# A change to a kernel

A Trainium2 kernel in Tile for eight cores. Each change is traced through the code before it is run; then its result is given, and at the end why.

## The inputs

From the reference program:

~~~python
kernel_name = 'mk_seq_preln_d1_jaxref_r4_85541d'
_drawn_inputs = setup_float32
def setup_float32(seed: int=0):
    np.random.seed(seed)
    _w = jnp.asarray
    def _L0_attn_setup():
        import jax, jax.numpy as jnp
        import numpy as np
        B, T, D, H = (64, 128, 256, 256)
        key = jax.random.key(0)
        k1, k2, k3 = jax.random.split(key, 3)
        scale = 0.02
        return {'x': jax.random.normal(k1, (B, T, D), dtype=jnp.float32), 'Wi': jax.random.normal(k2, (H, D), dtype=jnp.float32) * scale, 'bi': jnp.zeros((H,), dtype=jnp.float32), 'Wh': jax.random.normal(k3, (H, H), dtype=jnp.float32) * scale, 'bh': jnp.zeros((H,), dtype=jnp.float32)}
    _L0_attn_in = _L0_attn_setup()
    def _L0_ffn_setup():
        import jax, jax.numpy as jnp
        import numpy as np
        B, T, D = (4, 512, 256)
        H, DH, E, SEL = (8, 64, 5, 2)
        def _topk_mask(logits, k):
            _, idx = jax.lax.top_k(logits, k)
            return jnp.sum(jax.nn.one_hot(idx, logits.shape[-1], dtype=logits.dtype), axis=-2)
        key = jax.random.key(0)
        ks = jax.random.split(key, 7)
        s = 0.02
        x = jax.random.normal(ks[0], (B, T, D), dtype=jnp.float32)
        Wq = jax.random.normal(ks[1], (D, H * DH), dtype=jnp.float32) * s
        Wk = jax.random.normal(ks[2], (D, H * DH), dtype=jnp.float32) * s
        Ws = jax.random.normal(ks[3], (D, H * E), dtype=jnp.float32) * s
        Wd = jax.random.normal(ks[4], (D, H * E), dtype=jnp.float32) * s
        Wv = jax.random.normal(ks[5], (E, D, DH), dtype=jnp.float32) * s
        Wo = jax.random.normal(ks[6], (E, DH, D), dtype=jnp.float32) * s
        return {'x': x, 'Wq': Wq, 'Wk': Wk, 'Ws': Ws, 'Wd': Wd, 'Wv': Wv, 'Wo': Wo}
    _L0_ffn_in = _L0_ffn_setup()
    _d = {'L0_attn_x': _L0_attn_in['x'], 'L0_attn_Wi': _L0_attn_in['Wi'], 'L0_attn_bi': _L0_attn_in['bi'], 'L0_attn_Wh': _L0_attn_in['Wh'], 'L0_attn_bh': _L0_attn_in['bh'], 'L0_ffn_Wq': _L0_ffn_in['Wq'], 'L0_ffn_Wk': _L0_ffn_in['Wk'], 'L0_ffn_Ws': _L0_ffn_in['Ws'], 'L0_ffn_Wd': _L0_ffn_in['Wd'], 'L0_ffn_Wv': _L0_ffn_in['Wv'], 'L0_ffn_Wo': _L0_ffn_in['Wo']}
    _x0 = _d['L0_attn_x']
    _d['L0_attn_x'] = jax.random.normal(jax.random.fold_in(jax.random.key(0), 1), (2, 2048, 256), dtype=_x0.dtype)
    del _x0
    return _d
def setup_float32(seed=0):
    import zlib
    import numpy as np
    out = dict(_drawn_inputs(seed))
    spreads = {'L0_attn_bi': (0.0, 0.1), 'L0_attn_bh': (0.0, 0.1)}
    factors = {'L0_ffn_Wq': 8.0,
     'L0_ffn_Wk': 8.0,
     'L0_ffn_Ws': 7.448,
     'L0_ffn_Wd': 5.795,
     'L0_ffn_Wv': 2.752,
     'L0_ffn_Wo': 2.773}
    for name, (base, spread) in spreads.items():
        noise = np.random.default_rng([zlib.crc32(name.encode()), seed]).standard_normal(out[name].shape)
        drawn = base * np.exp(spread * noise) if base else spread * noise
        out[name] = jnp.asarray(drawn.astype(out[name].dtype))
    for name, factor in factors.items():
        out[name] = (out[name] * factor).astype(out[name].dtype)
    return out
def setup_inputs():
    return {k: jnp.asarray(v).astype(jnp.bfloat16) for k, v in setup_float32(0).items()}
~~~

## The kernel

This version passes the check below. Parts that the changes do not touch are left out, as marked.

~~~python
import ml_dtypes
import numpy as np
import concourse.bass as bass
from concourse import mybir
ACT = mybir.ActivationFunctionType
OP = mybir.AluOpType
AX = mybir.AxisListType
ET = mybir.EngineType
F32 = mybir.dt.float32
I32 = mybir.dt.int32
BF = mybir.dt.bfloat16
NH = 8
ROUNDS = 8
# ... lines 14 to 21 stand in the diff
RING = 14
def input_shard_spec():
    return {}
def exact_path(tc, ins, out):
    nc = tc.nc
    V, S, G, P = nc.vector, nc.scalar, nc.gpsimd, nc.tensor
    bf = ml_dtypes.bfloat16
    identf_d = nc.inline_tensor(np.eye(128, dtype=np.float32), name="fb_ident_f")
    identb_d = nc.inline_tensor(np.eye(128).astype(bf), name="fb_ident_b")
    xf = ins["L0_attn_x"][:, :, :].rearrange("b t d -> (b t) d")
    of = out[:, :, :].rearrange("b t d -> (b t) d")
# ... lines 33 to 36 left out
    ):
        identf = k.tile([128, 128], F32, name="f_identf")
        identb = k.tile([128, 128], BF, name="f_identb")
        nc.sync.dma_start(out=identf[:], in_=identf_d[:, :])
# ... lines 41 to 60 left out
        wo = k.tile([128, 3, 256], BF, name="f_wo")
        wof = ins["L0_ffn_Wo"][:, :, :].rearrange("e k d -> (e k) d")
        nc.sync.dma_start(out=wo[:, 0:2, :], in_=wof[0:256, :].rearrange("(a p) d -> p a d", p=128))
        nc.sync.dma_start(out=wo[0:64, 2, :], in_=wof[256:320, :])
# ... lines 65 to 67 left out
        with nc.allow_non_contiguous_dma("bias vectors"):
            for i, n in enumerate(("L0_attn_bi", "L0_attn_bh")):
                nc.sync.dma_start(out=bb[:, i, :], in_=ins[n][:].rearrange("(a p) -> p a", p=128))
        V.tensor_tensor(bias[:], bb[:, 0, :], bb[:, 1, :], OP.add)
        def layer_norm(dst, src):
# ... lines 73 to 77 left out
            S.activation(rs[:], mv[:, 1:2], ACT.Sqrt, bias=eps[:, 0:1])
            V.reciprocal(rs[:], rs[:])
            V.tensor_scalar(dst, src, mv[:, 0:1], rs[:, 0:1], OP.subtract, OP.mult)
        with tc.psum_pool(name="fp", bufs=1) as ps:
            for i, n in enumerate(("L0_attn_Wi", "L0_attn_Wh")):
# ... lines 83 to 85 left out
                for a in range(2):
                    for b in range(2):
                        P.transpose(m[:, b, a * 128:(a + 1) * 128], wb[:, a, b * 128:(b + 1) * 128], identb[:])
                V.tensor_copy(wT[:, i], m[:])
            with tc.For_i(0, 16, 1) as n:
                for b in range(2):
                    xt = t.tile([128, 256], BF, name="f_xt")
                    xv = ins["L0_attn_x"][b, :, :].rearrange("(n p) d -> n p d", p=128)
                    nc.sync.dma_start(out=xt[:], in_=xv[bass.ds(n, 1), :, :].squeeze(0))
# ... lines 95 to 97 left out
                    for a in range(2):
                        P.transpose(tr[:, a, :], xn[:, a * 128:(a + 1) * 128], identf[:])
# ... lines 100 to 102 left out
                    for mm in range(2):
                        for a in range(2):
                            P.matmul(xi[:, mm, :], wT[:, 0, a, mm * 128:(mm + 1) * 128], xT[:, a, :],
                                     start=a == 0, stop=a == 1)
                    for mm in range(2):
                        V.tensor_scalar(H[:, mm, b, bass.ds(n * 128, 128)], xi[:, mm, :], bias[:, mm:mm + 1], None,
                                        OP.add)
# ... lines 110 to 112 left out
            with tc.For_i(0, 256, 1) as i:
                xin = t.tile([128, 2, 2, 8], F32, name="f_xin")
                V.tensor_copy(xin[:], H[:, :, :, bass.ds(i * 8, 8)])
                for u in range(8):
                    r = ps.tile([128, 2, 2], F32, name="f_r")
                    for mm in range(2):
                        for j in range(2):
                            P.matmul(r[:, mm, :], wT[:, 1, j, mm * 128:(mm + 1) * 128], hc[:, j, :],
                                     start=j == 0, stop=j == 1)
                    V.tensor_tensor(hz[:], r[:], xin[:, :, :, u], OP.add)
                    S.activation(hc[:], hz[:], ACT.Tanh)
                    V.tensor_copy(xin[:, :, :, u], hc[:])
                V.tensor_copy(H[:, :, :, bass.ds(i * 8, 8)], xin[:])
            with tc.For_i(0, 16, 1) as n:
                for b in range(2):
                    xt = t.tile([128, 256], BF, name="f_xt")
                    xv = ins["L0_attn_x"][b, :, :].rearrange("(n p) d -> n p d", p=128)
                    nc.sync.dma_start(out=xt[:], in_=xv[bass.ds(n, 1), :, :].squeeze(0))
# ... lines 131 to 133 left out
                    for a in range(2):
                        P.transpose(tr[:, a, :], hs[:, a, :], identf[:])
                    x2 = t.tile([128, 256], F32, name="f_x2")
                    V.tensor_tensor(x2[:], tr[:].rearrange("p a b -> p (a b)"), xt[:], OP.add)
# ... lines 138 to 142 left out
                    for a in range(2):
                        P.transpose(tr2[:, a, :], xn[:, a * 128:(a + 1) * 128], identf[:])
# ... lines 145 to 148 left out
                    for p in range(4):
                        for which, dst in ((0, QT), (1, KT)):
                            m = ps.tile([128, 128], F32, name="f_xi")
                            c0 = which * 512 + p * 128
                            for a in range(2):
                                P.matmul(m[:], wq[:, a, c0:c0 + 128], xTb[:, a, :], start=a == 0, stop=a == 1)
                            V.tensor_copy(dst[:, p, bass.ds(n * 128 + b * 2048, 128)], m[:])
                    lg = ps.tile([128, 80], F32, name="f_m")
                    for a in range(2):
                        P.matmul(lg[:], xT[:, a, :], wg[:, a, :], start=a == 0, stop=a == 1)
                    gl = t.tile([128, 16, 5], F32, name="f_gl")
                    V.tensor_copy(gl[:].rearrange("p g e -> p (g e)"), lg[:])
                    cmp = t.tile([128, 16, 5, 5], F32, name="f_cmp")
                    V.memset(cmp[:], 0.0)
                    for e in range(5):
                        ge = gl[:, :, e:e + 1]
                        if e > 0:
                            V.tensor_tensor(cmp[:, :, e, 0:e], gl[:, :, 0:e], ge.to_broadcast([128, 16, e]), OP.is_ge)
                        if e < 4:
                            V.tensor_tensor(cmp[:, :, e, e + 1:5], gl[:, :, e + 1:5],
                                            ge.to_broadcast([128, 16, 4 - e]), OP.is_gt)
                    mk = t.tile([128, 16, 5], F32, name="f_mk")
                    V.tensor_reduce(mk[:], cmp[:], AX.X, OP.add)
# ... lines 172 to 175 left out
                    S.activation(sg[:], gl[:, 0:8, :], ACT.Tanh, scale=0.5)
                    V.tensor_scalar(sg[:], sg[:], 1.0, 0.5, OP.add, OP.mult)
# ... lines 178 to 181 left out
                    xvs = t.tile([128, 5, 64], F32, name="f_xvs")
# ... lines 183 to 193 left out
        ):
            with tc.For_i(0, 16, 1) as n:
                for b in range(2):
# ... lines 197 to 204 left out
                    for h in range(8):
# ... lines 206 to 226 left out
                        at = t.tile([128, 64], F32, name="f_at")
# ... lines 228 to 236 left out
                    gT = t.tile([128, 3, 128], BF, name="f_gT")
# ... lines 238 to 249 left out
def kernel(tc, ins, outs):
    nc = tc.nc
    x, out = ins["L0_attn_x"], outs[0]
    V, S, G, P = nc.vector, nc.scalar, nc.gpsimd, nc.tensor
# ... lines 254 to 261 left out
    ):
# ... lines 263 to 270 left out
        def misctile(shape, dt=F32):
            return miscp.tile(shape, dt, name="misc", tag="misc")
        def acctile(shape):
            return accp.tile(shape, F32, name="acc", tag="acc")
# ... lines 275 to 301 left out
        S.dma_start(out=identb[:], in_=identb_d[:, :])
        S.dma_start(out=wi[:], in_=ins["L0_attn_Wi"][:, :].rearrange("(a p) d -> p a d", p=128))
        S.dma_start(out=wh[:], in_=ins["L0_attn_Wh"][:, :].rearrange("(a p) d -> p a d", p=128))
        G.dma_start(out=b2[0:1, :], in_=ins["L0_attn_bi"][:].unsqueeze(0))
        G.dma_start(out=b2[1:2, :], in_=ins["L0_attn_bh"][:].unsqueeze(0))
        S.dma_start(out=wqk[:, :, 0:512], in_=ins["L0_ffn_Wq"][:, :].rearrange("(a p) d -> p a d", p=128))
        S.dma_start(out=wqk[:, :, 512:1024], in_=ins["L0_ffn_Wk"][:, :].rearrange("(a p) d -> p a d", p=128))
# ... lines 309 to 313 left out
        G.dma_start(out=wvg[:, :, 320:360], in_=ins["L0_ffn_Ws"][:, :].rearrange("(a p) d -> p a d", p=128))
        G.dma_start(out=wvg[:, :, 360:400], in_=ins["L0_ffn_Wd"][:, :].rearrange("(a p) d -> p a d", p=128))
        wo = w.tile([128, 3, 256], BF, name="wo")
        wof = ins["L0_ffn_Wo"][:, :, :].rearrange("e k d -> (e k) d")
        G.dma_start(out=wo[:, 0:2, :], in_=wof[0:256, :].rearrange("(a p) d -> p a d", p=128))
        G.dma_start(out=wo[0:64, 2, :], in_=wof[256:320, :])
# ... lines 320 to 337 left out
        identf = w.tile([128, 128], F32, name="identf")
# ... lines 339 to 352 left out
        wvc = w.tile([128, 2, 320], BF, name="wvc")
# ... lines 354 to 384 left out
        S.activation(rs1[:], mv[:, :, 1], ACT.Sqrt, bias=epsc[:, 0:1])
        S.activation(xf8[:], epsc[:], ACT.Tanh)
# ... lines 387 to 389 left out
        V.tensor_tensor(rs1[0:NH, 4:5], rs1[0:NH, 4:5], hf[:], OP.mult)
# ... lines 391 to 394 left out
        trs = [etile(b, [128, 2, 136]) for b in (4, 5, "M", "X")]
        V.tensor_scalar(xnh[:], xhalo[:], mv[0:NH, 4, 0:1], rs1[0:NH, 4:5], OP.subtract, OP.mult)
        def xhat_a(g):
            c0, c1 = COLS[g]
            V.tensor_scalar(xn[:, g, :], xo[:, g, :], mv[:, g, 0:1], rs1[:, g:g + 1], OP.subtract, OP.mult)
            tr = trs[g]
            for dk in range(2):
                o = 0
                if g == 0:
                    o = NH
                    P.transpose(tr[:, dk, 0:NH], xnh[:, dk * 128:(dk + 1) * 128], identf[0:NH, 0:NH])
                P.transpose(tr[:, dk, o:o + 128], xn[:, g, dk * 128:(dk + 1) * 128], identf[:])
            S.copy(xhi[:, :, c0:c1], tr[:, :, 0:c1 - c0])
# ... lines 408 to 412 left out
        def fill(g):
# ... lines 414 to 416 left out
            R.append(r)
            for i, xx in enumerate((xhi, xlo)):
                for mm in range(2):
                    ms = slice(mm * 128, (mm + 1) * 128)
                    if i == 0:
                        P.matmul(r[:, mm, 0:n], b2[:, ms], fl2[:, c0:c1], start=mm == 0, stop=False,
                                 skip_group_check=True)
                    for dk in range(2):
                        P.matmul(r[:, mm, 0:n], wiT[:, dk, ms], xx[:, dk, c0:c1], start=False,
                                 stop=i == 1 and dk == 1, skip_group_check=True)
# ... lines 427 to 430 left out
        def tanh_step(k, g):
# ... lines 432 to 435 left out
            if k == 1:
                S.activation(d[:, :, 1 + c0:1 + c1], r[:, :, 0:n], ACT.Tanh)
                return
            cur = hof(k)
            S.activation(cur[:, :, c0:c1], r[:, :, 0:n], ACT.Tanh)
# ... lines 441 to 443 left out
        def mm_step(k, g):
# ... lines 445 to 447 left out
            for mm in range(2):
                for j in range(2):
                    P.matmul(R[g][:, mm, 0:n], whT[:, j, mm * 128:(mm + 1) * 128], d[:, j, c0:c1],
                             start=False, stop=j == 1, skip_group_check=True)
# ... lines 452 to 474 left out
        for i in range(2):
            G.tensor_tensor(wsq[:], wqk[:, :, i * 512:(i + 1) * 512], wqk[:, :, i * 512:(i + 1) * 512], OP.mult)
            f = 256
            while f >= 1:
                dst = wsq[:, :, 0:f] if f > 1 else nsq[:, i, :].unsqueeze(2)
                G.tensor_tensor(dst, wsq[:, :, 0:f], wsq[:, :, f:2 * f], OP.add)
                f //= 2
        x2b = w.tile([128, 2, 512], BF, name="x2b")
# ... lines 483 to 487 left out
        xvb = w.tile([128, 4, 320], BF, name="xvb")
# ... lines 489 to 495 left out
        okw = w.tile([128, 1], F32, name="okw")
        nrm = [None]
        def norm0():
            nrm[0] = etile(5, [128, 4])
            P.matmul(nrm[0][:], onesf[:], nsq[:].rearrange("p a b -> p (a b)"), start=True, stop=True)
        norm_ops = [
            norm0,
            lambda: V.tensor_copy(nr[:], nrm[0][:]),
            lambda: V.tensor_tensor(nr[:, 0:2], nr[:, 0:4:2], nr[:, 1:4:2], OP.add),
            lambda: V.tensor_tensor(nr[:, 0:1], nr[:, 0:1], nr[:, 1:2], OP.mult),
            lambda: V.tensor_scalar(okw[:], nr[:, 0:1], QK_MAX * QK_MAX, None, OP.is_le),
            lambda: V.tensor_scalar(onesf[:], onesf[:], okw[:, 0:1], None, OP.mult),
        ]
        for k in range(2, ROUNDS):
            for g in range(4):
                tanh_step(k, g)
                if norm_ops and k >= 6 and g > 0:
                    norm_ops.pop(0)()
                if evq and g == 2:
                    center_ev(*evq.pop(0))
                mm_step(k, g)
                if pieces and g in (0, 2):
                    bank, a, part, lo, hi_, fin = pieces.pop(0)
# ... lines 519 to 521 left out
                    if fin:
                        evq.append((cm[0], a, part))
        q0, k0, stt = etile(4, [128, 512]), etile(5, [128, 512]), etile("M", [128, 4, 2])
        xvs = []
        lg = acctile([128, 4, 80])
        def logits(q):
            for dk in range(2):
                P.matmul(lg[:, q, :], x2f[:, dk, q * 128:(q + 1) * 128], wgc[:, dk, :],
                         start=dk == 0, stop=dk == 1)
        for g in range(4):
            c = slice(g * 128, g * 128 + 128)
            tanh_step(ROUNDS, g)
            hs = hof(ROUNDS)[:, :, NH + g * 128:NH + g * 128 + 128]
            V.tensor_tensor(x2b[:, :, c], xT[:, :, c], hs, OP.add)
            G.tensor_tensor(x2f[:, :, c], xT[:, :, c], hs, OP.add)
            for which, dst in ((0, q0), (1, k0)):
                for dk in range(2):
                    P.matmul(dst[:, c], wqkc[:, dk, which * 512:which * 512 + 128], x2b[:, dk, c],
                             start=dk == 0, stop=dk == 1)
# ... lines 541 to 552 stand in the diff
        for g in range(4):
            for dk in range(2):
                P.matmul(stt[:, g, 1:2], sq[:, dk, g * 128:g * 128 + 128], mean1[:], start=False,
                         stop=dk == 1, skip_group_check=True)
# ... lines 557 to 574 stand in the diff
            V.tensor_tensor(diag[:, h2 * 2:h2 * 2 + 2, :], identf[:].unsqueeze(1).to_broadcast([128, 2, 128]),
                            rst[:, h2 * 2:h2 * 2 + 2].unsqueeze(2).to_broadcast([128, 2, 128]), OP.mult)
        gl = [w.tile([128, 32, 5], F32, name=f"gl{i}") for i in range(2)]
        gls = w.tile([128, 4, 40], F32, name="gls")
        cmp = w.tile([128, 4, 32, 5], BF, name="cmp")
        c2 = w.tile([128, 2, 32, 5], BF, name="c2")
        rank = [w.tile([128, 32, 5], BF, name=f"rank{i}") for i in range(2)]
        rsth = w.tile([128, 4], F32, name="rsth")
        th = w.tile([128, 4, 40], F32, name="th")
        wv = w.tile([128, 4, 8, 5], BF, name="wv")
        mo_mask = w.tile([128, 4, 40], BF, name="mo_mask")
        def rank_ops(i):
            g_ = gl[i]
            def op(e, lo, hi_, cop):
                n = hi_ - lo
                dst = cmp[:, lo:hi_, :, e].rearrange("p a g -> p g a")
                src = g_[:, :, lo:hi_] if cop == OP.is_ge else g_[:, :, lo + 1:hi_ + 1]
                return lambda: V.tensor_tensor(dst, src, g_[:, :, e:e + 1].to_broadcast([128, 32, n]), cop)
            ops = [op(e, 0, e, OP.is_ge) for e in range(1, 5)] + [op(e, e, 4, OP.is_gt) for e in range(4)]
            ops.append(lambda: V.tensor_tensor(c2[:], cmp[:, 0:2], cmp[:, 2:4], OP.add))
            ops.append(lambda: V.tensor_tensor(rank[i][:], c2[:, 0], c2[:, 1], OP.add))
# ... lines 596 to 610 stand in the diff
                                   rank[0][:].rearrange("p (q g) e -> p q (g e)", q=4), 2.0, th[:],
                                   OP.is_lt, OP.mult)
        def gates_o():
            for f in rank_ops(1):
                f()
            V.tensor_scalar(mo_mask[:], rank[1][:].rearrange("p (q g) e -> p q (g e)", q=4), 2.0, None, OP.is_lt)
        def qk_mm(dst, which, p):
            for dk in range(2):
                P.matmul(dst, wqkc[:, dk, which * 512 + p * 128:which * 512 + p * 128 + 128], x2b[:, dk, :],
                         start=dk == 0, stop=dk == 1)
        for h2 in range(2):
            c = slice(h2 * 256, h2 * 256 + 256)
            bc = etile(h2, [128, 256])
# ... lines 624 to 635 stand in the diff
            c.__exit__(None, None, None)
        ew_cm.__exit__(None, None, None)
        sc_cms = [tc.psum_pool(name=f"sc{i}", bufs=1) for i in range(3)]
        scps = [c.__enter__() for c in sc_cms]
        nsc = [0]
        def sctile(i=None):
            if i is None:
                i = (0, 2)[nsc[0] % 2]
                nsc[0] += 1
            return scps[i].tile([128, 2, 512], F32, name=f"sc{i}", tag="sc")
# ... lines 646 to 649 left out
        t2_cm = tc.sbuf_pool(name="t2", bufs=2, reuse_waits="tile")
        t2 = t2_cm.__enter__()
# ... lines 652 to 655 left out
        oall = [w.tile([128, 8, n], BF, name=f"oall{i}") for i, n in enumerate((512, 256, 258))]
        krem = [[w.tile([128, 2, 512], BF, name=f"krem{i}_{j}") for j in range(3)] for i in range(2)]
        vrem = [[w.tile([128, 4, 4, 65], BF, name=f"vrem{i}_{j}") for j in range(3)] for i in range(2)]
        ofin = [w.tile([128, 2, 256], BF, name=f"ofin{i}") for i in range(2)]
        olast = w.tile([128, 258], BF, name="olast")
        G.memset(olast[:, 256:258], 1.0)
        with tc.collective(replica_groups=ALL8, sems=7,
                           shared_outs=[t[:] for t in kall + vall + oall]) as cc:
            def gather(i, dst, src):
                inc = cc.remote_dma_broadcast_einops(
                    dst[:], src, remote_sem=cc.sems[i], repeat="R p f -> S R p f" if i < 4 else "R p f -> S p R f")
# ... lines 667 to 672 left out
            tiles = [(p, ps, 0, half) for p in range(4) for ps in range(2) for half in range(2)]
            tiles += [(p, ps, j, half) for (p, ps) in chunks[:-1] for j in range(1, 4) for half in range(2)]
            tiles += [(3, 1, j, qt) for qt in ("a", "b") for j in range(1, 4)]
            prob = {}
            def qk(p, ps, j, half):
                kt_ = kown[:, p, :] if j == 0 else krem[p // 2][j - 1][:, p % 2, :]
                t = sctile()
                if half in ("a", "b"):
                    q0_ = ps * 256 + (128 if half == "b" else 0)
                    for kt in range(4):
                        for hh in range(2):
                            b = hh * 64
                            P.matmul(t[:, hh, kt * 128:(kt + 1) * 128], kt_[b:b + 64, kt * 128:(kt + 1) * 128],
                                     qT[b:b + 64, p, q0_:q0_ + 128], start=True, stop=True)
                for k2 in range(2 if half in (0, 1) else 0):
                    kt = half * 2 + k2
                    for hh in range(2):
                        b = hh * 64
                        P.matmul(t[:, hh, k2 * 256:(k2 + 1) * 256], kt_[b:b + 64, kt * 128:(kt + 1) * 128],
                                 qT[b:b + 64, p, ps * 256:(ps + 1) * 256], start=True, stop=True)
                pt = (opool if j == 0 else ppool).tile([128, 2, 512], BF, name="po" if j == 0 else "pt")
                S.activation(pt[:], t[:], ACT.Exp, scale=0.125)
                prob[(p, ps, j, half)] = pt
            wvx = {}
            def gv_expand(hh, q):
                t = t2.tile([128, 4, 5, 64], BF, name="wvx", bufs=6)
                G.tensor_copy(t[:], wv[:, q, hh * 4:hh * 4 + 4, :].unsqueeze(3).to_broadcast([128, 4, 5, 64]))
                wvx[(hh, q)] = t
            def gv_mul(hh, q, direct=False):
                pr = t2.tile([128, 4, 5, 64], BF, name="pr", bufs=4)
                xb = xvb[:, q, :].rearrange("p (e k) -> p e k", e=5).unsqueeze(1).to_broadcast([128, 4, 5, 64])
                wb = wv[:, q, hh * 4:hh * 4 + 4, :].unsqueeze(3).to_broadcast([128, 4, 5, 64])
                V.tensor_tensor(pr[:], xb, wb if direct else wvx[(hh, q)][:], OP.mult)
                wvx[(hh, q, "p")] = pr
            vps = {}
            def gv_sum(hh, q):
                if hh not in vps:
                    vps[hh] = sctile(1)
                pr = wvx[(hh, q, "p")]
                o = vps[hh][:, q // 2, (q % 2) * 256:(q % 2) * 256 + 256]
                first = (q // 2, hh) not in vps
                vps[(q // 2, hh)] = True
                for e in range(5):
                    P.matmul(o.rearrange("p (h k) -> p h k", h=4), identb[:], pr[:, :, e, :],
                             start=first and e == 0, stop=e == 4, skip_group_check=True)
            def gv_ev(hh, u, eng):
                dst = vown[hh][:, u * 2:u * 2 + 2, :, 0:64]
                src = vps[hh][:, u, :].rearrange("p (q h k) -> p q h k", q=2, h=4)
                (S.copy if eng is S else V.tensor_copy)(dst, src)
            Gs = [w.tile([128, 2, 320], F32, name=f"G{i}") for i in range(2)]
            oacc = {}
            npair = [0]
            accs = {}
            def pair(n):
                k = npair[0]
                npair[0] += 1
                if k < 3 or k % 2 == 0:
# ... lines 730 to 744 stand in the diff
                    parts = [(hh, pt[:, hh, kt * 128:(kt + 1) * 128], kt) for kt in range(4)]
                else:
# ... lines 747 to 752 stand in the diff
                                 stop=last and n >= len(parts) - 2, skip_group_check=True)
                if hh == 1:
                    prob.pop((p, ps, j, half))
                if last:
                    if j == 0:
                        t = w.tile([128, 4, 65], F32, name=f"oacc{p}{ps}")
                        oacc[(p, ps)] = t
                        V.tensor_copy(t[:], accs[0][0])
                        V.scalar_tensor_tensor(t[:], accs[0][1], 1e-30, t[:], OP.add, OP.add)
                    elif tail:
                        combine_tail(0 if half == "a" else 1)
                    else:
                        combine(p, ps)
            sched = []
            tails = {}
            def combine(p, ps):
                at = t2.tile([128, 4, 65], F32, name="at")
                V.tensor_tensor(at[:], accs[0][0], oacc[(p, ps)][:], OP.add)
                V.tensor_tensor(at[:], accs[0][1], at[:], OP.add)
                rc = t2.tile([128, 2, 2, 1], F32, name="rc")
                rcv = rc[:].rearrange("p a b c -> p (a b) c")
                V.reciprocal(rcv, at[:, :, 64:65])
                mo = t2.tile([128, 2, 2, 5], F32, name="mo")
                mk = mo_mask[:, ps * 2:ps * 2 + 2, p * 10:p * 10 + 10].rearrange("p q (h e) -> p h q e", h=2)
                V.tensor_tensor(mo[:], mk, rc[:].to_broadcast([128, 2, 2, 5]), OP.mult)
                T = t2.tile([128, 4, 5, 64], BF, name="T")
                Tv = T[:].rearrange("p (h q) e k -> p h (q e k)", h=2)
                gv = Gs[ps][:].rearrange("p q f -> p (q f)")
                if p < 3:
                    V.tensor_tensor(T[:], at[:, :, 0:64].unsqueeze(2).to_broadcast([128, 4, 5, 64]),
                                    mo[:].rearrange("p h q e -> p (h q) e").unsqueeze(3).to_broadcast([128, 4, 5, 64]),
                                    OP.mult)
                    if p == 0:
                        G.tensor_tensor(gv, Tv[:, 0], Tv[:, 1], OP.add)
                    else:
                        G.tensor_tensor(gv, gv, Tv[:, 0], OP.add)
                        d = gbs[ps][:].rearrange("p q f -> p (q f)") if p == 2 else gv
                        G.tensor_tensor(d, gv, Tv[:, 1], OP.add)
                    V.tensor_copy(rsum[:, p * 2 + ps, :].unsqueeze(2), at[:, :, 64:65])
                    return
                V.tensor_tensor(T[:], at[:, :, 0:64].unsqueeze(2).to_broadcast([128, 4, 5, 64]),
# ... lines 794 to 806 stand in the diff
                V.tensor_tensor(mo[:], mo_mask[:, 2 + qt, 30:40].rearrange("p (h e) -> p h e", h=2),
                                rc[:].to_broadcast([128, 2, 5]), OP.mult)
                T = t2.tile([128, 4, 5, 64], BF, name="T")
                for hh in range(2):
                    V.tensor_tensor(T[:, hh * 2 + qt], at[:, hh, 0:64].unsqueeze(1).to_broadcast([128, 5, 64]),
# ... lines 812 to 820 stand in the diff
            def t_sum(m, src, first, last):
                for c in range(3):
                    n = 128 if c < 2 else 64
                    P.matmul(m[0:n, c, :], src[:, c * 128:c * 128 + n], identb[:], start=first and c == 0, stop=last,
                             skip_group_check=True)
# ... lines 826 to 850 stand in the diff
                    gather(5 + qt, oall[1 + qt], ofin[1][:, 0, :] if qt == 0 else olast[:])
                    nc.sync.dma_start(out=of[1, :, :, qt, :], in_=oall[1 + qt][:, :, 0:256])
                elif qt == 1:
                    gather(4, oall[0], ofin[0][:].rearrange("p a b -> p (a b)"))
                    for q_ in range(2):
                        nc.sync.dma_start(out=of[0, :, :, q_, :],
                                          in_=oall[0][:].rearrange("p r (q d) -> p r q d", q=2)[:, :, q_, :])
            xrow = w.tile([128, 4, 256], F32, name="xrow")
# ... lines 859 to 875 stand in the diff
                        P.transpose(m[:, q, dk * 128:(dk + 1) * 128], x2f[:, dk, c:c + 128], identf[:])
                V.tensor_copy(xrow[:, h2 * 2:h2 * 2 + 2, :], m[:])
            def kq_mm(p):
                t = sctile(1)
                for which in (1, 0):
                    qk_mm(t[:, which, :], which, p)
                return t
            kqt = {}
            junk = w.tile([1, 1], BF, name="junk")
            def after(t):
                G.tensor_copy(junk[:], t)
# ... lines 887 to 942 stand in the diff
            mids = {1: lambda: x_rows(0), 2: lambda: x_rows(1), 3: state_check}
            units = [t + (hh,) for t in tiles for hh in range(2)]
            base = 32
            done = [0]
            def pv_next():
                k = done[0]
                done[0] += 1
                pv(*units[k])
# ... lines 951 to 981 stand in the diff
            V.tensor_reduce(vmin[:], vote[:], AX.X, OP.min)
            bad = w.tile([1, 1], I32, name="bad")
            V.tensor_scalar(bad[:], vmin[:], 127.5, None, OP.is_lt)
            redo = nc.values_load(bad[0:1, 0:1], min_val=0, max_val=1)
        dr_cm.__exit__(None, None, None)
        t2_cm.__exit__(None, None, None)
        own_cm.__exit__(None, None, None)
        pp_cm.__exit__(None, None, None)
# ... lines 990 to 995 left out
~~~

## The check

Each version is built for the chip and then run in the instruction-level simulator with its race detector on. The run must end, and the outputs must be finite and agree with the reference within bounds. A version can fail by a data race, a semaphore race, a deadlock, NaN or inf, wrong values, a read of memory that it has not written, or a refusal by the build. The simulator fills memory that was never written with NaN and refuses most reads of bytes that still belong to an earlier tile. Tile gives a tile its slot at its first write; tiles of one tag take their slots in the order in which the code first writes them, while other ready work may be reordered; a deadlock over slots is found when the kernel is built.

## Change 1, to the kernel above

~~~diff
--- before.py
+++ after.py
@@ -14,8 +14,8 @@
 NBF = 5
 COLS = ((0, 136), (136, 264), (264, 392), (392, 520))
 ALL8 = [list(range(8))]
-PV_AT = 12
-PV_RATE = 2.5
+PV_EARLY = {12: 2, 13: 4, 15: 6, 16: 8}
+PV_AT = 17
 H_TOL = 2e-3
 SUM_LO, SUM_HI = 1e-25, 1e30
 QK_MAX = 5120.0
@@ -541,12 +541,12 @@
             for dk in range(2):
                 P.matmul(stt[:, g, 0:1], x2b[:, dk, c], mean1[:], start=g == 0 and dk == 0,
                          stop=dk == 1, skip_group_check=True)
+        def xv_mm(g):
             xv = etile(g, [128, 320])
             xvs.append(xv)
             for dk in range(2):
-                P.matmul(xv[:], x2b[:, dk, c], wvc[:, dk, :], start=dk == 0, stop=dk == 1)
-            if g > 0:
-                logits(g - 1)
+                P.matmul(xv[:], x2b[:, dk, g * 128:g * 128 + 128], wvc[:, dk, :], start=dk == 0, stop=dk == 1)
+        xv_mm(0)
         for h2 in range(2):
             c = slice(h2 * 256, h2 * 256 + 256)
             V.tensor_tensor(sq[:, :, c], x2b[:, :, c], x2b[:, :, c], OP.mult)
@@ -557,18 +557,18 @@
         hdif = w.tile([128, 2, 512], F32, name="hdif")
         G.tensor_tensor(hdif[:], hof(ROUNDS)[:, :, NH:], hof(ROUNDS - 1)[:, :, NH:], OP.subtract)
         S.activation(xf8[:], epsc[:], ACT.Sqrt)
-        for q in range(2):
-            S.copy(xvb[:, q, :], xvs[q][:])
-        logits(3)
+        for g in (1, 2, 3):
+            xv_mm(g)
+        logits(0)
         v2 = ew.tile([128, 4], F32, name="v2")
         S.activation(v2[:], stt[:, :, 0], ACT.Square)
-        S.copy(xvb[:, 2, :], xvs[2][:])
+        S.copy(xvb[:, 0, :], xvs[0][:])
         V.scalar_tensor_tensor(v2[:], stt[:, :, 1], 1e-5, v2[:], OP.add, OP.subtract)
         V.tensor_scalar(v2[:], v2[:], 1e-5, None, OP.max)
         rst = w.tile([128, 4], F32, name="rst")
-        V.tensor_copy(xvb[:, 3, :], xvs[3][:])
         S.activation(rst[:], v2[:], ACT.Sqrt)
         V.reciprocal(rst[:], rst[:])
+        S.copy(xvb[:, 1, :], xvs[1][:])
         S.activation(xf8[:], epsc[:], ACT.Exp)
         diag = ew.tile([128, 4, 128], F32, name="diag")
         for h2 in range(2):
@@ -596,15 +596,12 @@
             return ops
         def gl_view(i):
             return gl[i][:].rearrange("p (q g) e -> p q (g e)", q=4)
-        V.tensor_copy(gl_view(0), lg[:, :, 0:40])
-        G.tensor_tensor(gls[:], gl_view(0), rst[:].unsqueeze(2).to_broadcast([128, 4, 40]), OP.mult)
-        G.tensor_scalar(rsth[:], rst[:], 0.5, None, OP.mult)
-        r0 = rank_ops(0)
-        for _ in range(5):
-            r0.pop(0)()
         def gates_v():
+            S.activation(th[:], gls[:], ACT.Tanh, scale=0.5)
+            S.copy(gl_view(1), lg[:, :, 40:80])
             for f in r0:
                 f()
+            qk_ev(1, 1, kqt[1][:, 1, :])
             V.scalar_tensor_tensor(th[:], th[:], 1.0, rsth[:].unsqueeze(2).to_broadcast([128, 4, 40]),
                                    OP.add, OP.mult)
             V.scalar_tensor_tensor(wv[:].rearrange("p q h e -> p q (h e)"),
@@ -624,12 +621,20 @@
             P.matmul(bc[:], onesf[:], diag[:, h2 * 2:h2 * 2 + 2, :].rearrange("p a b -> p (a b)"),
                      start=True, stop=True)
             S.copy(rbc[:, c], bc[:])
-        S.activation(th[:], gls[:], ACT.Tanh, scale=0.5)
-        S.copy(gl_view(1), lg[:, :, 40:80])
+        for q in (1, 2, 3):
+            logits(q)
+        S.copy(xvb[:, 2, :], xvs[2][:])
+        V.tensor_copy(xvb[:, 3, :], xvs[3][:])
         for h2 in range(2):
             c = slice(h2 * 256, h2 * 256 + 256)
             V.tensor_tensor(qT[:, 0, c], q0[:, c], rbc[:, c], OP.mult)
             V.tensor_tensor(kown[:, 0, c], k0[:, c], rbc[:, c], OP.mult)
+        V.tensor_copy(gl_view(0), lg[:, :, 0:40])
+        G.tensor_tensor(gls[:], gl_view(0), rst[:].unsqueeze(2).to_broadcast([128, 4, 40]), OP.mult)
+        G.tensor_scalar(rsth[:], rst[:], 0.5, None, OP.mult)
+        r0 = rank_ops(0)
+        for _ in range(5):
+            r0.pop(0)()
         def qk_ev(p, which, t):
             V.tensor_tensor((qT if which == 0 else kown)[:, p, :], t, rbc[:], OP.mult)
         for c in reversed(ep_cms):
@@ -730,15 +735,24 @@
                     return acctile([128, n, 65])[:], misctile([128, n, 65])[:]
                 t = sctile(1)
                 return tuple(t[:, r, 0:n * 65].rearrange("p (n k) -> p n k", k=65) for r in range(2))
-            def idle_bank():
-                return sctile(1)[:, 0, :] if npair[0] % 2 else acctile([128, 512])[:]
+            def idle_pair():
+                if npair[0] % 2:
+                    t = sctile(1)
+                    return t[:, 0, :], t[:, 1, :]
+                return acctile([128, 512])[:], misctile([128, 512])[:]
             def pv(p, ps, j, half, hh):
                 pt = prob[(p, ps, j, half)]
                 tail = half in ("a", "b")
                 first = hh == 0 and j <= 1 and (tail or half == 0)
                 last = hh == 1 and j in (0, 3) and (tail or half == 1)
-                if first:
-                    accs[0] = pair(2 if tail else 4)
+                if first and tail:
+                    accs[0] = (sctile(1)[:, 0, 0:130].rearrange("p (n k) -> p n k", k=65) if half == "a"
+                               else acctile([128, 2, 65])[:],)
+                    qt = 0 if half == "a" else 1
+                    P.matmul(accs[0][0], identf[:], oacc[(3, 1)][:].rearrange("p (h q) k -> p h q k", h=2)[:, :, qt],
+                             start=True, stop=False, skip_group_check=True)
+                elif first:
+                    accs[0] = pair(4)
                 h = 2 * p + hh
                 vt = vown[h // 4] if j == 0 else vrem[h // 4][j - 1]
                 if tail:
@@ -747,6 +761,10 @@
                     parts = [(hh * 2 + qt, pt[:, hh, k2 * 256 + qt * 128:k2 * 256 + qt * 128 + 128], half * 2 + k2)
                              for k2 in range(2) for qt in range(2)]
                 for n, (o, lhs, kt) in enumerate(parts):
+                    if tail:
+                        P.matmul(accs[0][0][:, o, :], lhs, vt[:, kt, h % 4, :], start=False, stop=last and n == 3,
+                                 skip_group_check=True)
+                        continue
                     for r in range(2):
                         rows = slice(r * 64, r * 64 + 64)
                         P.matmul(accs[0][r][:, o, :], lhs[rows], vt[rows, kt, h % 4, :], start=first and n == 0,
@@ -794,13 +812,9 @@
                                 mo[:].rearrange("p h q e -> p (h q) e").unsqueeze(3).to_broadcast([128, 4, 5, 64]),
                                 OP.mult)
                 V.tensor_copy(rsum[:, p * 2 + ps, :].unsqueeze(2), at[:, :, 64:65])
-                sched.append((stage_a, (0, 0, T)))
-                sched.append((stage_a, (0, 1, T)))
+                sched.append(T)
             def combine_tail(qt):
-                at = t2.tile([128, 2, 65], F32, name="att")
-                V.tensor_tensor(at[:], accs[0][0], oacc[(3, 1)][:].rearrange("p (h q) k -> p h q k", h=2)[:, :, qt],
-                                OP.add)
-                V.tensor_tensor(at[:], accs[0][1], at[:], OP.add)
+                at = accs[0][0]
                 rc = t2.tile([128, 2, 1], F32, name="rct")
                 V.reciprocal(rc[:], at[:, :, 64:65])
                 mo = t2.tile([128, 2, 5], F32, name="mot")
@@ -812,9 +826,8 @@
                                     mo[:, hh, :].unsqueeze(2).to_broadcast([128, 5, 64]), OP.mult)
                 V.tensor_copy(rsum[:, 7, qt * 2:qt * 2 + 2].unsqueeze(2), at[:, :, 64:65])
                 tails[qt] = T
-                if qt == 1:
-                    sum_check()
-            gTs = [w.tile([128, 2, 3, 128], BF, name=f"gT{i}") for i in range(2)]
+            gTa = [[w.tile([128, 2, 128], BF, name=f"gTa{i}{q}") for q in range(2)] for i in range(2)]
+            gTb = [[w.tile([64, 128], BF, name=f"gTb{i}{q}") for q in range(2)] for i in range(2)]
             gbs = [w.tile([128, 2, 320], BF, name=f"gb{i}") for i in range(2)]
             of = out[:, :, :].rearrange("b t d -> (b t) d").rearrange("(r s q p) d -> s p r q d", r=8, s=2, q=2, p=128)
             mg = {}
@@ -826,25 +839,21 @@
             def stage_g(qt):
                 mg[qt] = sctile()[:, 0, 0:384].rearrange("p (a b) -> p a b", a=3)
                 t_sum(mg[qt], gbs[1][:, qt, :], True, False)
-            def stage_a(arg):
-                ps, qt, T = arg
-                if ps == 0:
-                    m = idle_bank()[:, 0:384].rearrange("p (a b) -> p a b", a=3)
-                    t_sum(m, gbs[0][:, qt, :], True, False)
-                else:
-                    m = mg[qt]
+            def stage_a(ps, qt, T, m):
                 for hh in range(2):
                     t_sum(m, T[:, hh * 2 + qt].rearrange("p e k -> p (e k)"), False, hh == 1)
-                ev = V.tensor_copy if ps == 0 else S.copy
-                ev(gTs[ps][:, qt, 0:2, :], m[:, 0:2, :])
-                ev = S.copy if ps == 1 and qt == 0 else V.tensor_copy
-                ev(gTs[ps][0:64, qt, 2, :], m[0:64, 2, :])
-            def stage_b(arg):
-                ps, qt = arg
-                o = (idle_bank() if ps == 0 else sctile()[:, 0, :])[:, 0:256]
+                (V.tensor_copy if ps == 0 else S.copy)(gTa[ps][qt][:], m[:, 0:2, :])
+                V.tensor_copy(gTb[ps][qt][:], m[0:64, 2, :])
+            def stage_a0(T):
+                banks = idle_pair()
+                for qt in range(2):
+                    m = banks[qt][:, 0:384].rearrange("p (a b) -> p a b", a=3)
+                    t_sum(m, gbs[0][:, qt, :], True, False)
+                    stage_a(0, qt, T, m)
+            def stage_b(ps, qt, o):
                 for c in range(3):
-                    n = 128 if c < 2 else 64
-                    P.matmul(o, gTs[ps][0:n, qt, c, :], wo[0:n, c, :], start=c == 0, stop=c == 2)
+                    lhs = gTa[ps][qt][:, c, :] if c < 2 else gTb[ps][qt][:]
+                    P.matmul(o, lhs, wo[0:128 if c < 2 else 64, c, :], start=c == 0, stop=c == 2)
                 dst = olast[:, 0:256] if ps == 1 and qt == 1 else ofin[ps][:, qt, :]
                 V.tensor_tensor(dst, o, xrow[:, ps * 2 + qt, :], OP.add)
                 if ps == 1:
@@ -859,17 +868,22 @@
             rsum = w.tile([128, 8, 4], F32, name="rsum")
             hmax = w.tile([128, 1], F32, name="hmax")
             okr = w.tile([128, 8, 4], F32, name="okr")
-            ok1 = w.tile([128, 1], F32, name="ok1")
+            okr2 = w.tile([128, 8, 4], F32, name="okr2")
             def state_check():
                 V.tensor_reduce(hmax[:], hdif[:].rearrange("p a b -> p (a b)"), AX.X, OP.max, apply_absolute_value=True)
                 V.scalar_tensor_tensor(okw[:], hmax[:], H_TOL, okw[:], OP.is_le, OP.mult)
             def sum_check():
-                V.tensor_scalar(okr[:], rsum[:], SUM_LO, None, OP.is_ge)
-                V.scalar_tensor_tensor(okr[:], rsum[:], SUM_HI, okr[:], OP.is_le, OP.mult)
-                V.tensor_reduce(ok1[:], okr[:].rearrange("p a b -> p (a b)"), AX.X, OP.min)
-                V.tensor_tensor(olast[:, 256:257], ok1[:], okw[:], OP.mult)
+                G.tensor_scalar(okr[:], rsum[:], SUM_LO, None, OP.is_ge)
+                G.tensor_scalar(okr2[:], rsum[:], SUM_HI, None, OP.is_le)
+                G.tensor_tensor(okr[:], okr[:], okr2[:], OP.mult)
+                o = okr[:].rearrange("p a b -> p (a b)")
+                f = 16
+                while f >= 1:
+                    G.tensor_tensor(o[:, 0:f], o[:, 0:f], o[:, f:2 * f], OP.mult)
+                    f //= 2
+                G.tensor_tensor(olast[:, 256:257], o[:, 0:1], okw[:], OP.mult)
             def x_rows(h2):
-                m = idle_bank().rearrange("p (a b) -> p a b", a=2)
+                m = idle_pair()[0].rearrange("p (a b) -> p a b", a=2)
                 for q in range(2):
                     for dk in range(2):
                         c = (h2 * 2 + q) * 128
@@ -887,56 +901,62 @@
             def side(i):
                 if i == -1:
                     kqt[1] = kq_mm(1)
-                    qk_ev(1, 1, kqt[1][:, 1, :])
+                    gates_v()
+                    qk_ev(1, 0, kqt[1][:, 0, :])
                     gather(0, kall[0], kown[:, 0:2, :].rearrange("p a b -> p (a b)"))
                     fetch(krem[0], kall[0], "p a b -> p (a b)")
-                    gates_v()
-                    qk_ev(1, 0, kqt[1][:, 0, :])
-                    for hh, q in ((0, 2), (0, 0), (0, 1), (1, 0), (1, 1)):
+                    for hh, q in ((0, 0), (0, 1), (0, 2), (0, 3), (1, 0)):
                         gv_expand(hh, q)
-                    gv_mul(0, 3, True)
-                    for q in (2, 0, 1):
-                        gv_mul(0, q)
                 elif i == 1:
                     kqt[2] = (acctile([128, 512]), misctile([128, 512]))
+                    gv_mul(0, 0)
                     for which in (1, 0):
                         qk_mm(kqt[2][which][:], which, 2)
                         qk_ev(2, which, kqt[2][which][:])
-                elif i == 6:
-                    gv_sum(0, 3)
+                        if which:
+                            gv_mul(0, 1)
+                    gv_mul(0, 2)
+                    gv_mul(0, 3)
                 elif i == 7:
-                    gv_sum(0, 2)
-                    gv_ev(0, 1, S)
                     gv_sum(0, 0)
                     gv_sum(0, 1)
+                elif i == 8:
                     gv_ev(0, 0, S)
+                    kqt[3] = (acctile([128, 512]), misctile([128, 512]))
+                    for which in (1, 0):
+                        qk_mm(kqt[3][which][:], which, 3)
+                elif i == 9:
+                    gv_sum(0, 2)
+                elif i == 10:
+                    gv_sum(0, 3)
+                    gv_mul(1, 0)
+                    gv_ev(0, 1, V)
+                    gv_expand(1, 1)
                     gather(1, vall[0], vown[0][:].rearrange("p a b c -> p (a b c)"))
                     fetch(vrem[0], vall[0], "p a b c -> p (a b c)")
                     gv_expand(1, 2)
                     gv_expand(1, 3)
-                    gv_mul(1, 0)
-                    gv_mul(1, 1)
-                elif i == 8:
-                    kqt[3] = (acctile([128, 512]), misctile([128, 512]))
                     for which in (1, 0):
-                        qk_mm(kqt[3][which][:], which, 3)
                         qk_ev(3, which, kqt[3][which][:])
                     after(vrem[0][2][0:1, 0, 0, 0:1])
                     gather(2, kall[1], kown[:, 2:4, :].rearrange("p a b -> p (a b)"))
                     fetch(krem[1], kall[1], "p a b -> p (a b)")
+                    gv_mul(1, 1)
                     gv_mul(1, 2)
-                elif i in (10, 11):
-                    gv_sum(1, i - 10)
-                    if i == 11:
-                        gv_ev(1, 0, V)
-                        gv_mul(1, 3)
-                elif i in (13, 14):
-                    gv_sum(1, i - 11)
-                    if i == 14:
+                elif i == 12:
+                    gv_sum(1, 0)
+                elif i == 13:
+                    gv_mul(1, 3)
+                elif i == 14:
+                    gv_sum(1, 1)
+                    gv_ev(1, 0, V)
+                elif i in (15, 16):
+                    gv_sum(1, i - 13)
+                    if i == 16:
                         gv_ev(1, 1, V)
-                elif i == 22:
+                elif i == 24:
                     gates_o()
-                elif i == 30:
+                elif i == 28:
                     after(krem[1][2][0:1, 0, 0:1])
                     gather(3, vall[1], vown[1][:].rearrange("p a b c -> p (a b c)"))
                     fetch(vrem[1], vall[1], "p a b c -> p (a b c)")
@@ -951,31 +971,32 @@
                 r, pos = divmod(k - base, 12)
                 if pos == 5 and r in mids:
                     mids[r]()
-                if r == 6 and pos == 9:
-                    for fn, arg in sched:
-                        fn(arg)
+                if r == 6 and pos == 10:
+                    stage_a0(sched[0])
                 if r == 7 and pos == 3:
-                    stage_b((0, 0))
-                    stage_b((0, 1))
+                    for qt, o in enumerate((acctile([128, 256]), misctile([128, 256]))):
+                        stage_b(0, qt, o[:])
             side(-1)
             pos = {t: k for k, t in enumerate(tiles)}
             for i in range(len(tiles)):
                 qk(*tiles[i])
                 side(i)
+                target = PV_EARLY.get(i, 0)
                 if i >= PV_AT:
-                    target = (i - PV_AT + 1) * PV_RATE
-                    while done[0] < target and done[0] < len(units) and pos[units[done[0]][:4]] <= i - 2:
-                        pv_next()
+                    target = 8 + (i - PV_AT + 1) * (len(units) - 8) / (len(tiles) - PV_AT)
+                while done[0] < min(target, len(units)) and pos[units[done[0]][:4]] <= i - 2:
+                    pv_next()
             while done[0] < len(units) - 2:
                 pv_next()
             stage_g(0)
-            stage_a((1, 0, tails[0]))
+            stage_g(1)
             pv_next()
             pv_next()
-            stage_b((1, 0))
-            stage_g(1)
-            stage_a((1, 1, tails[1]))
-            stage_b((1, 1))
+            for qt in range(2):
+                stage_a(1, qt, tails[qt], mg[qt])
+                if qt == 0:
+                    sum_check()
+                stage_b(1, qt, misctile([128, 256])[:] if qt == 0 else sctile(1)[:, 0, 0:256])
             vote = misctile([1, 8])
             P.matmul(vote[:], ones1[:], oall[2][:, :, 256:257].rearrange("p r f -> p (r f)"), start=True, stop=True)
             vmin = w.tile([1, 1], F32, name="vmin")
~~~

### Trace

1. Hunks in order.
 - Constants: `PV_EARLY` replaces the early part of `PV_RATE`; `PV_AT` is 17.
 - Head: `xv_mm` moves after the loop; the order of `logits`, the `xvb` copies, the `gl_view` copies, `gls`, `rsth` and `r0` changes. Buffers are etile banks 0-3 and `lg` (acc).
 - `gates_v` takes the gate `Tanh`, the `lg` read and one `qk_ev`.
 - `idle_pair` replaces `idle_bank`; the tail accumulates in one bank seeded from `oacc[(3, 1)]`.
 - `sched` holds `T`; `gTs` splits into `gTa`/`gTb`; the stages take explicit banks.
 - `sum_check` moves to G with `okr2`.
 - `side`, `pv_next`, the main loop and the ending are rescheduled.

2. Does a bank get reused before its `xv` is read? `bc = etile(h2, ...)` takes banks 0 and 1. `S.copy(xvb[:, 0, :], ...)` and the copy of `xvb[:, 1, :]` both precede it in code. `xvs[2]` and `xvs[3]` sit in banks 2 and 3 and are copied before `reversed(ep_cms)` exits. `xvs` is appended 0,1,2,3. All four slices are written before `gv_mul`.

3. `lg` is four groups of 80 columns, 1280 bytes, one bank. Each `logits(q)` starts and finishes before the next, so a start that clears bits harms no open sum. `logits(0)`, then 1-3, all precede `V.tensor_copy(gl_view(0), ...)`. The second half is now read in `gates_v`, after the ep pools close. `lg` comes from `accp`, which later code still uses, so it outlives them. The next acc tile is `kqt[2]` in `side(1)`, after `side(-1)` has run `gates_v`.

4. Names in `gates_v`: `kqt[1]` is set on the line before the call; `qk_ev`, `r0`, `gls` and `rsth` exist by then. `kown` for p=1 is written before `gather(0, ...)`. `wv` is complete before the first `gv_expand`. `Tanh` next to `Exp` is legal; the builder places table loads.

5. Slot order of sc1 by hand: `kqt[1]`; `vps[0]` first written at side 7, last read by `gv_ev(0, 1, V)` at side 10; `vps[1]` at sides 12-16; then pair 3. Units done: 2 at i=12, 4 at 13, none new at 14, 6 at 15, 8 at 16. At 17 the target is 8+120/47=10.55, so 11; at 18 it is 13.1, so 14, which opens unit 12, pair 3, on sc1 after side 16. Pair 0 on acc/misc opens at i=12, after `kqt[3]` is evacuated at side 10. No older tile is touched after its successor's first write.

6. `gv_sum(0, 0)` starts bank 0; `gv_sum(0, 1)` with start False finds clear bits in its columns and overwrites. Bank 1 repeats this with q=2,3. This follows the Trainium skill's page on PSUM: a first matmul clears the bits of the whole bank, and later groups on disjoint columns overwrite. `pr` has 4 buffers: the fifth, (1,0) at side 10, follows `gv_sum(0, 0)` at side 7; the eighth, at side 13, follows `gv_sum(0, 3)`. `wvx` has 6: the seventh, (1,2), reuses (0,0), last read at side 1. Neither wraps onto a live tile.

7. Readiness: `qk_ev(3, ...)` at side 10 precedes `qk(12)`. `vown[0]` is finished at side 10 before `gather(1)` and before unit 0 at i=12. `vown[1]` ends at side 16, before unit 16. `vrem[1]` is fetched at side 28; a chunk with p=2 reads it no earlier than unit 56, near i=35. `gates_o` at 24 precedes the first combine, unit 43, at i=30.

8. Does slower consumption exhaust probability tiles? At `qk(26)` tiles 16-26 are outstanding, eleven. The pool sizes are left out. Even with ten, exp 26 waits for unit 33, issued in the same trip on data older than tile 26, and PE reaches it with its two alternating score slots. For the own tiles, exp 14 could at worst wait for units issued at i=15. No cycle follows from printed lines.

9. Tail. There are 32+84+12=128 units; tails are 116-121 and 122-127. Pairs number 15, k=14 being acc/misc. Tail a takes sc1 and tail b acc. The seed matmul uses fp32 `identf` and fp32 `oacc` as [128,2,65], start True, writing all 130 columns; the data matmuls add with start False over 128 rows and `o`=hh. Thus each covers the two 64-row halves the old code split. `combine_tail` reads PSUM with one PSUM input per vector instruction, which is legal.

10. Idle banks. At unit 114 `npair` is 15, so `stage_a0` takes sc1, whose pair 13 ended at unit 103; it is evacuated before tail a in order. At unit 119 `stage_b(0, ...)` takes acc/misc, free after unit 115; tail b takes acc at 122. `x_rows(0)` at `npair`=10 takes acc while sc1 works, and leaves its misc tile unwritten; a slot is taken only at first write, so it holds none.

11. Would `sched[0]` be empty at unit 114? `chunks` is left out. If (3,0) were seventh, its combine would come at unit 115; but then the old loop at unit 113 would have found `sched` empty and left `gTs[0]` unwritten. So it is earlier. `T` has two buffers: tail b's `T` reuses the seventh chunk's, read by G adds; `tails[0]` and `tails[1]` together fill exactly two.

12. Ending. `stage_g(0)` and `stage_g(1)` take opposite score slots after the last `qk`. `gTb` is 64 rows, matching `wo[0:64]`. The output banks are misc and sc1, both drained. `sum_check` reads `rsum` after both tails wrote row 7; the halving 16..1 multiplies 32 flags; its G operands are all in SBUF. `olast[:, 256:257]` precedes `gather(6)`. Space: gT stays 3072 bytes, `okr2` adds 128.

13. The riskiest new access is the seeded tail bank, closed by the seed covering every column with `start=True` before the adds. Pool sizes and `chunks` remain unseen. No fault was found, so the forecast is that the version passes.

Verdict before the run: it passes the check (chance of passing: 82 in 100).

### Result

The version passed the check.

## Why change 1 passed

A near version deadlocked:

~~~text
concourse.bass_interp.DeadlockException: Deadlock detected!
Tile sc1_2434 (needed by I-2435, InstMatmult from kernel.py::856) is waiting for a slot of tag 'sc' of pool 'sc1' (bufs=1); all of that tag's slots are held by sc1_2405.
If the tiles on a line above must be live at the same time, raise bufs= for their tag or give some of them another tag.
Core 0, ins I-2436, InstMatmult from kernel.py::856 deadlocked waiting for instruction I-2435, InstMatmult from kernel.py::856 to start in instruction I-2436
Core 0, ins I-2437, InstMatmult from kernel.py::856 deadlocked waiting for instruction I-2436, InstMatmult from kernel.py::856 to start in instruction I-2437
[cut]
~~~

From that version to this one:

~~~diff
--- before.py
+++ after.py
@@ -975,6 +975,6 @@
                     stage_a0(sched[0])
                 if r == 7 and pos == 3:
-                    for qt, o in enumerate(idle_pair()):
-                        stage_b(0, qt, o[:, 0:256])
+                    for qt, o in enumerate((acctile([128, 256]), misctile([128, 256]))):
+                        stage_b(0, qt, o[:])
             side(-1)
             pos = {t: k for k, t in enumerate(tiles)}
~~~

The easiest place to break is the bank for `stage_b(0, ...)`. It runs at r 7, pos 3, which is unit 32+84+3 = 119. Tail a covers units 116 to 121 and accumulates in `sctile(1)` from its seed matmul until `combine_tail` has read it. The pool `sc1` has one slot.

The near version asked `idle_pair()` for the bank. That function assumes the last opened pair shows which bank is busy, but the tails no longer call `pair`. Fifteen pairs have been opened, so `npair[0]` is 15, odd, and it returns `sctile(1)`. The new tile must wait until tail a is drained, but tail a's remaining matmuls, units 120 and 121, come later on the same tensor queue.

The message reports this: `sc1_2434`, needed by `I-2435`, waits while `sc1_2405` holds the slot (bufs=1). Counted from the diff, line 856 is the `P.matmul` in `stage_b`, so `I-2435` to `I-2437` are its three matmuls for `qt` 0. By the order of the code the sc1 tile before theirs, `sc1_2405`, is tail a's accumulator.

The passing line names `acctile([128, 256])` and `misctile([128, 256])`. Their last user, pair 14, ended at unit 115, and tail b takes acc only at unit 122. The deciding rule is in the message and the code: one slot per tag, and where `tc.manual_schedule` fixes the tensor engine's order, as in this kernel, a waiting matmul holds back those behind it.

On a chip. No chip run of this version is shown, and a pass in the simulator leaves that open.

The trace in hindsight. Steps 9 and 10 decided it: tail a on sc1, tail b on acc, and `stage_b(0, ...)` at unit 119 on acc and misc, free after unit 115. Step 10 did not spell out that sc1 would have blocked there, and step 13 ranked the seeded tail bank as riskier. Step 8 rested on unseen pool sizes, and steps 7 and 11 on the left-out `chunks`. The pass settles for the build and simulator that no slot cycle arises from the probability tiles and that `sched[0]` exists at unit 114.

To carry over. When a change moves some accumulators off a counter that picks the idle PSUM bank, recompute at each remaining call of that helper which banks are still open and whether the work that frees them is queued behind the new request.
